# A change to a kernel

A Trainium2 kernel in raw Bass. Each change is traced through the code before it is run; then its result is given, and at the end why.

## The inputs

From the reference program:

~~~python
kernel_name = 'mk_seq_postln_d1_jaxref_r4_b59cee'
_drawn_inputs = setup_inputs
def setup_inputs(seed: int=0):
    np.random.seed(seed)
    _w = jnp.asarray
    def _L0_attn_setup():
        import jax, jax.numpy as jnp
        import numpy as np
        IN_FEATURES = 512
        HEAD_NUM = 64
        D = IN_FEATURES // HEAD_NUM
        SCALE = float(np.sqrt(D))
        key = jax.random.key(seed)
        ks = jax.random.split(key, 9)
        F = IN_FEATURES
        x = jax.random.normal(ks[0], (4, 256, F), dtype=jnp.float32)
        w = lambda k: jax.random.normal(k, (F, F), dtype=jnp.float32) * 0.02
        b = lambda k: jax.random.normal(k, (F,), dtype=jnp.float32) * 0.01
        return {'x': x, 'Wq': w(ks[1]), 'bq': b(ks[2]), 'Wk': w(ks[3]), 'bk': b(ks[4]), 'Wv': w(ks[5]), 'bv': b(ks[6]), 'Wo': w(ks[7]), 'bo': b(ks[8])}
    _L0_attn_in = _L0_attn_setup()
    def _L0_ffn_setup():
        import jax, jax.numpy as jnp
        import numpy as np
        TOPK = 6
        CAP = 256
        ROUTE_SCALE = 1.0
        key = jax.random.key(seed)
        k = jax.random.split(key, 6)
        B, T, C = (2, 512, 512)
        E, H, HS = (64, 64, 128)
        std = 0.01
        return {'x': jax.random.normal(k[0], (B, T, C), jnp.float32), 'w_gate': jax.random.normal(k[1], (C, E), jnp.float32) * std, 'w_shared_up': jax.random.normal(k[2], (C, 2 * HS), jnp.float32) * std, 'w_shared_down': jax.random.normal(k[3], (HS, C), jnp.float32) * std, 'w_up': jax.random.normal(k[4], (E, C, 2 * H), jnp.float32) * std, 'w_down': jax.random.normal(k[5], (E, H, C), jnp.float32) * std}
    _L0_ffn_in = _L0_ffn_setup()
    _d = {'L0_attn_x': _L0_attn_in['x'], 'L0_attn_Wq': _L0_attn_in['Wq'], 'L0_attn_bq': _L0_attn_in['bq'], 'L0_attn_Wk': _L0_attn_in['Wk'], 'L0_attn_bk': _L0_attn_in['bk'], 'L0_attn_Wv': _L0_attn_in['Wv'], 'L0_attn_bv': _L0_attn_in['bv'], 'L0_attn_Wo': _L0_attn_in['Wo'], 'L0_attn_bo': _L0_attn_in['bo'], 'L0_ffn_w_gate': _L0_ffn_in['w_gate'], 'L0_ffn_w_shared_up': _L0_ffn_in['w_shared_up'], 'L0_ffn_w_shared_down': _L0_ffn_in['w_shared_down'], 'L0_ffn_w_up': _L0_ffn_in['w_up'], 'L0_ffn_w_down': _L0_ffn_in['w_down']}
    _x0 = _d['L0_attn_x']
    _d['L0_attn_x'] = jax.random.normal(jax.random.fold_in(jax.random.key(seed), 1), (1, 2048, 512), dtype=_x0.dtype)
    del _x0
    return _d
def setup_inputs(seed=0):
    import zlib
    import numpy as np
    out = dict(_drawn_inputs(seed))
    spreads = {}
    factors = {'L0_attn_Wq': 8.0,
     'L0_attn_bq': 8.0,
     'L0_attn_Wk': 8.0,
     'L0_attn_bk': 8.0,
     'L0_attn_Wv': 7.693,
     'L0_attn_bv': 8.0,
     'L0_attn_Wo': 6.288,
     'L0_attn_bo': 5.907,
     'L0_ffn_w_gate': 8.0,
     'L0_ffn_w_shared_up': 8.0,
     'L0_ffn_w_shared_down': 8.0,
     'L0_ffn_w_up': 8.0,
     'L0_ffn_w_down': 8.0}
    for name, (base, spread) in spreads.items():
        noise = np.random.default_rng([zlib.crc32(name.encode()), seed]).standard_normal(out[name].shape)
        drawn = base * np.exp(spread * noise) if base else spread * noise
        out[name] = jnp.asarray(drawn.astype(out[name].dtype))
    for name, factor in factors.items():
        out[name] = (out[name] * factor).astype(out[name].dtype)
    return out
~~~

## The kernel

This version passes the check below. Parts that the changes do not touch are left out, as marked.

~~~python
from contextlib import ExitStack
import numpy as np
import concourse.bass as bass
from concourse import mybir
F32 = mybir.dt.float32
F32R = mybir.dt.float32r
BF16 = mybir.dt.bfloat16
U32 = mybir.dt.uint32
ALU = mybir.AluOpType
ACT = mybir.ActivationFunctionType
AX = mybir.AxisListType
P = 128
BANK = 512
# ... lines 14 to 20 left out
def side_step(jobs):
    for job in jobs[:]:
        if next(job, "over") == "over":
            jobs.remove(job)
def build(nc, x, x_t, Wq, bq, Wk, bk, Wv, bv, Wo, bo, w_gate, w_sup, w_sdown, w_up, w_down, out):
    _, T, C = x.shape
    D = 64
    H = C // D
    SCALE = float(np.sqrt(8.0))
    E = w_gate.shape[2]
    HE = w_down.shape[1]
    HS = w_sdown.shape[0]
    KC = C // P
    TOPK, CAP, EPS = 6, 256, 1e-5
    NT = T // P
    QC = 256
    QT = QC // P
    NCH = T // QC
    HALF = T // 2
    KT4 = T // P // 4
    SKIP = 1 << 17
    WITH = C + TOPK
# ... lines 43 to 45 left out
    with ctx:
        def sb(name, shape, dt=F32, stack=ctx):
            return stack.enter_context(nc.sbuf_tensor(name, shape, dt))
        def sem(name):
            return ctx.enter_context(nc.semaphore(name))
# ... lines 51 to 59 left out
        pv_acc = ctx.enter_context(nc.psum_tensor("pv_acc", [P, BANK], F32))
        misc = ctx.enter_context(nc.psum_tensor("misc", [P, BANK], F32))
        ident = sb("ident", [P, P])
# ... lines 63 to 66 left out
        code_of = sb("code_of", [P, E], U32)
        att = ExitStack()
        rows_first = ExitStack()
        x_raw = [sb(f"x_raw{i}", [P, KC, BANK], F32, rows_first) for i in range(2)]
# ... lines 71 to 81 stand in the diff
        q_hi.append(sb("q_hi1", [P, 2 * BANK], F32R, early))
        q_lo.append(sb("q_lo1", [P, 2 * BANK], F32R, early))
        x_lo = sb("x_lo", [P, NT, KC, P], F32R, early)
        early.close()
        v_all = sb("v_all", [P, NT, C], F32, att)
        p_over_x = [sb(f"p_t1{u}", [P, 4, QC], F32, att) for u in range(4)]
        sb("unused", [P, 4 * BANK * 2], F32, att)
# ... lines 89 to 91 left out
        before = sb("before", [P, P], BF16, att)
        ones_bf = sb("ones_bf", [P, P], BF16, att)
        iota_e = sb("iota_e", [P, E], F32, att)
        count_so_far = sb("count_so_far", [P, E], BF16, att)
        row_min = sb("row_min", [P, 2, QT, 2], F32, att)
        row_sum = sb("row_sum", [P, 2, QT, 2], F32, att)
        row_inv = sb("row_inv", [P, QT], F32, att)
# ... lines 99 to 114 stand in the diff
        moments = sb("moments", [P, 18], F32, att)
        stats = (moments[:, 0:6], moments[:, 6:12])
        mean_var, rstd = (moments[:, 12:14], moments[:, 14:16]), (moments[:, 16:17], moments[:, 17:18])
        class Routing:
            def __init__(self, name):
                small = sb(f"small{name}", [P, 1 + 4 * TOPK], F32, att)
# ... lines 121 to 126 left out
                self.picked = sb(f"picked{name}", [P, E], BF16, att)
# ... lines 128 to 130 left out
                    "p (k e) -> p k e", e=E)
        routings = [Routing(name) for name in ("", "_late")]
        routings[0].over_turned(x1_t)
        scat = [sb(f"scat{j}", [P, TOPK], U32, att) for j in range(2)]
        moved.append(sb("moved1", [P, QC], F32, att))
        feats.append(sb("feats1", [P, H // 2, QC], F32, att))
        inv_all = [sb(f"inv_all{i}", [P, QC], F32, att) for i in range(2)]
        resid += [sb(f"resid{i}", [P, WITH], F32, att) for i in range(QT, 2 * QT)]
        att.close()
        NB, NY, NU, DEFER = 8, 4, 4, 3
        late = ExitStack()
        rows_all = sb("rows_all", [P, NB, 2, WITH])
        rows = [rows_all[:, i, :, :] for i in range(NB)]
        sup_w = sb("sup_w", [P, KC, 2 * HS])
        sdown_w = sb("sdown_w", [HS, C])
# ... lines 146 to 148 left out
        rows_behind = [sb(f"rows_behind_{part}", [P, KC, CAP], F32R, behind) for part in ("hi", "lo")]
# ... lines 150 to 177 left out
        NG, BY_PE = 7, 3
# ... lines 179 to 185 left out
        p_k, p_q, p_v = (sem(f"pe_{n}") for n in ("k", "q", "v"))
        p_scores, p_turned, p_pv = (sem(f"pe_{n}") for n in ("scores", "turned", "pv"))
        p_proj, p_x1t, p_gate, p_rank = (sem(f"pe_{n}") for n in ("proj", "x1_turned", "gate", "rank"))
        p_flip, p_up, p_down = (sem(f"pe_{n}") for n in ("rows_turned", "up", "down"))
        a_xhi, a_whi, a_khi, a_qhi = (sem(f"act_{n}") for n in ("x_hi", "w_hi", "k_hi", "q_hi"))
        a_exp, a_pt, a_acc = (sem(f"act_{n}") for n in ("exp", "p_turned", "acc"))
        a_x1t, a_score = sem("act_x1_turned"), sem("act_score")
        a_suphi, a_rhi, a_uphi, a_gate, a_y = (sem(f"act_{n}") for n in ("sup_hi", "rows_hi", "up_hi", "gate", "y"))
        v_xlo, v_wlo, v_klo, v_qlo, v_vadd = (sem(f"dve_{n}") for n in ("x_lo", "w_lo", "k_lo", "q_lo", "v_add"))
        v_min, v_pt, v_sum, v_inv = (sem(f"dve_{n}") for n in ("min", "p_turned", "sum", "inverse"))
# ... lines 196 to 203 left out
        d_bias, d_bv, d_once, d_wo, d_zero, d_sup = (sem(f"dma_{n}") for n in (
            "bias", "bv", "once", "wo", "zero", "sup"))
        d_qst, d_q = [sem(f"dma_q_store{i}") for i in range(2)], [sem(f"dma_q{i}") for i in range(2)]
# ... lines 207 to 211 left out
        SH = NT // 2 - DEFER
# ... lines 213 to 223 left out
        STEPS, LAG = 4, 6
        LAST = NCH * H * STEPS
        NS = NT // 2
        V_LATE = 2
# ... lines 228 to 234 left out
        def flips_at(n):
            if SH - 3 <= n < SH:
                return range(SH, SH + 3) if n == SH - 1 else range(0)
# ... lines 238 to 246 stand in the diff
            if 0 <= n < SH:
                takes += [("down", n)]
            takes += [("down", i) for i in outputs_at(n)]
        for kind in ("flip", "up", "down"):
            takes += [(kind, NI + d) for d in range(DEFER)]
        place_of = {take: i for i, take in enumerate(takes)}
        def slot_of_take(*take):
            return slots[place_of[take] % 3]
        def wait_bank(e, take, bank):
            if place_of[take] < 3:
                return
            kind, n = takes[place_of[take] - 3]
            if kind == "k":
                e.wait_ge(v_klo, 2 * n + 2)
            elif kind == "q":
                e.wait_ge(v_qlo, n + 1)
            elif kind == "v":
                e.wait_ge(v_vadd, n + 1)
            elif kind == "scores":
                e.wait_ge(v_min, n + 1)
            elif kind == "turn":
                e.wait_ge((a_pt, v_pt)[bank], n + 1)
            elif kind == "flip":
                e.wait_ge(v_rlo, n + 1)
            elif kind == "part":
                e.wait_ge(v_part, 2)
            elif kind == "up":
                e.wait_ge(v_hid, n + 1)
            elif n < SH or n >= NI:
                e.wait_ge(v_base, n + 1 if n < SH else n - E + 1)
            else:
                y_made(e, n - SH)
# ... lines 279 to 313 left out
        AHEAD, K_ROUTE, END = NB - 1, 16, NCH - 1
# ... lines 315 to 317 left out
        def prologue_over(e):
            e.wait_ge(p_v, NS)
            e.wait_ge(v_vadd, NS)
            e.wait_ge(g_const, 5)
            e.wait_ge(d_once, 32)
            for g in range(2):
                e.wait_ge(d_qst[g], 32 * (H // 2))
# ... lines 325 to 327 left out
        def attention_over(e):
            e.wait_ge(p_scores, LAST)
            e.wait_ge(p_pv, NCH * H)
        def head_out(e, m):
            if m % 2:
                e.wait_ge(d_feats, 16 * (m // 2 + 1))
            else:
# ... lines 335 to 342 stand in the diff
            return rows[NS - 1][:, j, :] if c == END else resid[c % 2 * QT + j][:, :]
        def rows_of_chunk(c, j):
            return sent_of_chunk(c, j)[:, 0:C]
# ... lines 346 to 371 left out
        def load_rows(e, n):
            b = rows_of_item(n)
            if n >= NI:
# ... lines 375 to 377 left out
                e.dma_start(rows[b][:, :, 0:C], x1_rows[group_of(n)]).then_inc(d_r[b], 16)
# ... lines 379 to 384 left out
            else:
                head_used(e, keys_under_rows(n))
                e.wait_ge(d_st, 16 * (NT - 4))
                e.dma_start(rows[b][:, :, 0:C], x1_rows[n]).then_inc(d_r[b], 16)
        def up_w(g):
            return up_pairs[g // 2 % NP][:, g % 2, :, :]
        def load_up(e, pair):
            b = pair % NP
            if pair >= NP:
                for g in (2 * (pair - NP), 2 * (pair - NP) + 1):
                    e.wait_ge(a_uphi, g + 1)
                    low_made(e, g)
            elif pair >= NB // 2:
                attention_over(e)
                if pair == 10:
                    e.wait_ge(p_proj, 2 * NCH)
                if 11 <= pair < 13:
                    e.wait_ge(p_proj, 2 * NCH)
                    for j in range(2):
                        e.wait_ge(d_scat[j], 16 * TOPK * END)
                    e.wait_ge(d_st, 16 * (NT - 4))
# ... lines 406 to 423 left out
        LAST_TILE, BESIDE, PIECES = NT - 1, NT - 4, 3
# ... lines 425 to 441 left out
        def sync(e):
            def load_x(i):
                g, ks = x_piece(i)
                e.dma_start(x_raw[g][:, ks, :], x_t[:, ks, g * BANK:(g + 1) * BANK]).then_inc(d_x[i], 16)
            def load_w(i):
                m, ks = w_piece(i)
                e.dma_start(w_raw[m][:, ks, :], (Wk, Wq, Wv)[m][:, ks, :]).then_inc(d_w[i], 16)
            for i in range(KC):
# ... lines 450 to 456 stand in the diff
            load_w(KC)
            e.dma_start(bv_all, bv.partition_broadcast(P)).then_inc(d_bv, 16)
            load_w(KC + 1)
# ... lines 460 to 465 left out
            e.dma_start(zero_hbm.rearrange("p (u n) -> p u n", n=ZW), zeros[:, :].unsqueeze(1).to_broadcast(
                [P, 2 * WITH // ZW, ZW])).then_inc(d_fill, 16)
# ... lines 468 to 477 left out
            def load_q(m):
                c, h = divmod(m, H)
                if m >= 2:
                    e.wait_ge(p_scores, 4 * (m - 2) + 4)
                src = q_hbm[h // 2, :, (h % 2) * D:(h % 2 + 1) * D, c * QC:(c + 1) * QC].rearrange("s c q -> c s q")
                for half in (slice(0, D), slice(D, P)):
                    e.dma_start(q_stack[m % 2][half, :, :].bitcast(F32), src).then_inc(d_q[m % 2], 16)
            for g in range(2):
                e.wait_ge(d_qst[g], 32 * (H // 2))
# ... lines 487 to 490 left out
            def store_x1(t, j):
                e.wait_ge(v_norm, t + 1)
                e.dma_start(x1_hbm[t * P:(t + 1) * P, :], resid[t % (2 * QT)][:, 0:C]).then_inc(
# ... lines 494 to 501 left out
            def load_resid(c, j):
                if c == END:
                    head_used(e, keys_under_rows(NS - 1))
                elif c >= 2:
                    e.wait_ge(d_scat[j], 16 * TOPK * (c - 1))
# ... lines 507 to 523 stand in the diff
                        e.dma_start(wo_last[half, :], Wo[D:P, KC - 1, :]).then_inc(d_wo_last, 16)
                elif s in (33, 35, 37):
                    load_up(e, (s - 33) // 2)
            def store_inverse(m):
# ... lines 528 to 531 left out
            def spread_inverse(m):
# ... lines 533 to 535 left out
                e.dma_start(inv_all[m % 2][0:D, :],
                            inv_hbm[m % 2].rearrange("p j -> (p j)").partition_broadcast(D)).then_inc(d_spread, 16)
            jobs = []
            for s in range(LAST + LAG + 4):
                mj, uj = divmod(s - LAG - 2, STEPS)
                if mj >= 0 and uj == STEPS - 1 and mj < LAST_HEAD:
# ... lines 542 to 544 left out
                    e.dma_start(moved[mj % 2][0:D, :], acc[D:P, :]).then_inc(d_moved, 16)
                mf, uf = divmod(s - LAG - 4, STEPS)
                if mf >= 0 and uf == STEPS - 1 and mf % 2 and mf < LAST_HEAD:
                    e.wait_ge(g_scaled, mf + 1)
                    e.dma_start(feats_of(mf // H)[D:P, (mf % H) // 2, :], moved[1][0:D, :]).then_inc(d_feats, 16)
# ... lines 550 to 756 left out
        def scalar(e):
            def split_weights(i):
                m, ks = w_piece(i)
# ... lines 760 to 766 stand in the diff
                e.activation(x_hi[:, 4 * g:4 * g + 4, ks, :].rearrange("p t k q -> p k t q"),
                             x_raw[g][:, ks, :].rearrange("p k (t q) -> p k t q", t=4), ACT.Copy).then_inc(a_xhi, 1)
            for i in range(KC):
# ... lines 770 to 772 left out
            e.wait_ge(d_bias, 32)
            for n in range(8):
                g, pair = divmod(n, H // 2)
# ... lines 776 to 786 stand in the diff
                    split_weights(KC)
            split_weights(KC + 1)
            for n in range(8):
                pair, g = divmod(n, 2)
# ... lines 791 to 793 left out
                e.activation(q_hi[g][:, :], slot_of_take("q", n)[:, :], ACT.Identity,
                             bias=bias_q[:, pair:pair + 1]).then_inc(a_qhi, 1)
            constants_in(e)
            def flip_x1(c, j):
# ... lines 798 to 802 left out
                e.activation(routing_of(c, j).x1_t[:, :, :], bank_of(c, j)[:, :].rearrange("p (k q) -> p k q", k=KC),
                             ACT.Copy).then_inc(a_x1t, 1)
# ... lines 805 to 829 left out
            for s in range(LAST + LAG + 4):
                r = s - LAG
                m, u = divmod(r, STEPS)
                mj, uj = divmod(r - 2, STEPS)
                if mj >= 0 and uj == STEPS - 1:
                    e.wait_ge(p_pv, mj + 1)
# ... lines 836 to 847 stand in the diff
                    jobs.append(chunk_end(mv // H))
                if s == LAST + 4:
                    e.wait_ge(d_sup, 32)
                    head_used(e, H - 1)
                    e.activation(sup_hi[:, :, :], sup_w[:, :, :], ACT.Copy).then_inc(a_suphi, 1)
                if 3 <= s < LAST + 3:
                    me, ue = divmod(s - 3, STEPS)
                    half, j = divmod(ue, QT)
                    e.wait_ge(v_min, 4 * me + 2 + j + 1)
                    keys = prob[:, me % 2, j, half * HALF:(half + 1) * HALF]
                    e.activation(keys, keys, ACT.Exp, bias=row_min[:, me % 2, j, 1:2], scale=-1.0,
                                 accum_out=row_sum[:, me % 2, j, half:half + 1]).then_inc(a_exp, 1)
# ... lines 860 to 863 left out
            for n in range(-LEAD, NI + 1):
                for f in flips_at(n):
# ... lines 866 to 868 left out
                    e.activation(rows_hi[f % LEAD][:, :, :],
                                 slot_of_take("flip", f)[:, :].rearrange("p (k q) -> p k q", k=KC),
                                 ACT.Copy).then_inc(a_rhi, 1)
# ... lines 872 to 933 left out
        def up_parts(n):
            if n < SH or n >= NI:
                bank = slot_of_take("up", n)
                return HS, bank[:, CAP:2 * CAP], bank[:, 0:CAP], hid[n % 2][:, :]
            pair, odd = divmod(n - SH, 2)
            bank = (pv_acc, misc)[odd]
            return HE, bank[0:HE, 0:CAP], bank[HE:2 * HE, 0:CAP], hid[pair % 2][odd * HE:(odd + 1) * HE, :]
        def vector(e):
# ... lines 942 to 948 stand in the diff
                four = slice(4 * g, 4 * g + 4)
                e.wait_ge(a_xhi, i + 1)
                e.tensor_tensor(x_lo[:, four, ks, :].rearrange("p t k q -> p k t q"),
                                x_raw[g][:, ks, :].rearrange("p k (t q) -> p k t q", t=4),
                                x_hi[:, four, ks, :].bitcast(F32).rearrange("p t k q -> p k t q"),
                                ALU.subtract).then_inc(v_xlo, 1)
            for i in range(KC):
                split_weights(i)
                split_x(i)
            split_x(KC)
# ... lines 959 to 971 stand in the diff
                    split_weights(KC)
            split_weights(KC + 1)
            for n in range(8):
                pair, g = divmod(n, 2)
                e.wait_ge(a_qhi, n + 1)
                e.scalar_tensor_tensor(
                    out=q_lo[g][:, :], in0=slot_of_take("q", n)[:, :], scalar=bias_q[:, pair:pair + 1],
                    in1=q_hi[g][:, :].bitcast(F32), op0=ALU.add, op1=ALU.subtract).then_inc(v_qlo, 1)
            e.wait_ge(d_bv, 16)
            def add_v(g):
                e.wait_ge(p_v, g + 1)
                if g == NS // 2:
                    for i in range(2):
                        e.wait_ge(d_qst[i], 32 * (H // 2))
                e.tensor_tensor(v_all[:, 2 * g:2 * g + 2, :],
                                slot_of_take("v", g)[:, :].rearrange("p (t n) -> p t n", t=2),
                                bv_all.unsqueeze(1).to_broadcast([P, 2, C]), ALU.add).then_inc(v_vadd, 1)
# ... lines 989 to 991 left out
            def add_resid(c, j):
# ... lines 993 to 995 left out
                e.tensor_tensor(to, bank_of(c, j)[:, :], to, ALU.add).then_inc(v_resid, 1)
            def add_part(j):
                bank = slot_of_take("part", 0)[:, 0:C] if j else misc[:, :]
# ... lines 999 to 1021 left out
            def score_experts(c, j):
                own, done, at = routing_of(c, j), v_route[j], K_ROUTE * c
# ... lines 1024 to 1027 left out
            def choose(c, j):
                own, done, at = routing_of(c, j), v_route[j], K_ROUTE * c
# ... lines 1030 to 1035 left out
            def mark(c, j):
                own, done, at = routing_of(c, j), v_route[j], K_ROUTE * c
# ... lines 1038 to 1042 left out
            def mark_any(c, j):
                own, done, at = routing_of(c, j), v_route[j], K_ROUTE * c
# ... lines 1045 to 1059 left out
            def find_place(c, j):
                own, done, at = routing_of(c, j), v_route[j], K_ROUTE * c
                e.wait_ge(done, at + 8)
                e.tensor_reduce(own.place[:, :], own.onehot[:, :, :], AX.X, ALU.add).then_inc(done, 1)
            def find_slots(c, j):
                own, done, at = routing_of(c, j), v_route[j], K_ROUTE * c
# ... lines 1066 to 1073 left out
            def sum_top(c, j):
                own, done, at = routing_of(c, j), v_route[j], K_ROUTE * c
# ... lines 1076 to 1078 left out
            def share(c, j):
                own, done, at = routing_of(c, j), v_route[j], K_ROUTE * c
# ... lines 1081 to 1135 left out
                yield from to(P1 + 30)
            jobs = []
            for s in range(LAST + LAG + 4):
# ... lines 1139 to 1150 stand in the diff
                if s == LAST + 5:
                    e.wait_ge(a_suphi, 1)
                    e.tensor_tensor(sup_lo[:, :, :], sup_w[:, :, :], sup_hi[:, :, :].bitcast(F32),
                                    ALU.subtract).then_inc(v_suplo, 1)
                if s < LAST:
                    ms, us = divmod(s, STEPS)
                    half, j = divmod(us, QT)
                    e.wait_ge(p_scores, s + 1)
                    if ms >= 2:
                        e.wait_ge(p_turned, 2 * ((ms - 2) * 4 + 2 * half + 1) + 2)
# ... lines 1161 to 1163 left out
                    e.tensor_scalar(
                        prob[:, ms % 2, j, half * HALF:(half + 1) * HALF], slot_of_take("scores", s)[:, :],
                        -1.0 / SCALE, first, ALU.mult, ALU.min,
                        accum_out=row_min[:, ms % 2, j, half:half + 1]).then_inc(v_min, 1)
                if s < V_LATE:
                    add_v(NS - V_LATE + s)
                if 0 <= r < LAST and u == 1:
                    e.wait_ge(a_exp, 4 * m + 4)
                    if m:
                        e.wait_ge(d_inv, 16 * m)
                    e.tensor_tensor(row_inv[:, :], row_sum[:, m % 2, :, 0], row_sum[:, m % 2, :, 1],
                                    ALU.add).then_inc(v_sum, 1)
# ... lines 1176 to 1258 left out
            for n, part in enumerate(FINAL):
# ... lines 1260 to 1272 left out
                e.tensor_scalar(f_mv[:, tiles, 1], f_mv[:, tiles, 1], EPS, None, ALU.add).then_inc(v_fin, 1)
                if LAST_TILE in part:
                    e.wait_ge(g_froot, 2 * n + 1)
                    e.tensor_scalar(base[:, LAST_TILE, :], base[:, LAST_TILE, :], f_mv[:, LAST_TILE, 0:1],
                                    f_rstd[:, LAST_TILE:LAST_TILE + 1], ALU.subtract, ALU.mult).then_inc(v_last, 1)
                else:
                    e.tensor_scalar(f_shift[:, tiles], f_mv[:, tiles, 0], -1.0, None, ALU.mult).then_inc(v_fin, 1)
        def tensor(e):
            def three_products(dst, weights, moving, done=None, first=lambda k: None):
                for k in range(KC):
                    first(k)
                    for n, (a, b) in enumerate(((0, 0), (0, 1), (1, 0))):
                        made = e.matmul(dst, weights[a](k), moving[b](k), start=(k, n) == (0, 0),
                                        stop=(k, n) == (KC - 1, 2))
                if done is not None:
                    made.then_inc(done, 1)
            def project(name, n, g, pair, w, halves=(0, 1)):
                slot = slot_of_take(name, n)
                wait_bank(e, (name, n), 0)
                def operands(k):
                    if (name, n, half) == ("k", 0, 0):
                        e.wait_ge(v_wlo, k + 1)
# ... lines 1295 to 1302 stand in the diff
                                   [lambda k: x_hi[:, four, k, :], lambda k: x_lo[:, four, k, :]],
                                   (p_k if name == "k" else p_q) if half else None, operands)
            for half in range(2):
                for n in range(3):
                    project("k", n, 0, n, 0, (half,))
# ... lines 1308 to 1312 left out
            e.wait_ge(v_wlo, KC + 2)
            def make_v(g):
                wait_bank(e, ("v", g), 0)
# ... lines 1316 to 1322 stand in the diff
            misc_read, late_read = [], [(a_acc, NCH * H)]
            def reads_of(c, j):
                return late_read if c == END and j else misc_read
# ... lines 1326 to 1328 left out
            def out_project(c, j):
# ... lines 1330 to 1333 left out
                for k in range(KC):
                    made = e.matmul(bank_of(c, j)[:, :], feats_of(c)[:, k, j * P:(j + 1) * P], wo_sb[:, k, :],
                                    start=k == 0, stop=k == KC - 1)
                made.then_inc(p_proj, 1)
# ... lines 1338 to 1340 left out
            def project_pairs(j):
                e.wait_ge(d_wo, 16)
                head_out(e, LAST_HEAD - 2)
                if j:
                    wait_bank(e, ("part", 0), 0)
# ... lines 1346 to 1361 left out
            def turn_x1(c, j):
                e.wait_ge(v_norm, 2 * c + j + 1)
                wait_misc(reads_of(c, j))
                for k in range(KC):
                    made = e.transpose(bank_of(c, j)[:, k * P:(k + 1) * P], rows_of_chunk(c, j)[:, k * P:(k + 1) * P],
# ... lines 1367 to 1369 left out
            def gate_scores(c, j):
                wait_misc(reads_of(c, j))
                for k in range(KC):
                    made = e.matmul(bank_of(c, j)[:, 0:E], routing_of(c, j).x1_t[:, k, :], wg_sb[:, k, :],
# ... lines 1374 to 1376 left out
            def rank(c, j):
                bank = bank_of(c, j)
# ... lines 1379 to 1402 left out
            def chunk_end(c):
# ... lines 1404 to 1408 left out
                for j, start in ((0, P0), (1, P1)):
                    yield from to(start + 1)
                    turn_x1(c, j)
                    yield from to(start + 3)
                    gate_scores(c, j)
# ... lines 1414 to 1449 stand in the diff
                    if m == 0:
                        e.wait_ge(v_vadd, NS)
                    else:
                        e.wait_ge(a_acc, m)
                    for kt in range(NT):
                        if kt % 4 == 0:
                            e.wait_ge(a_pt, STEPS * m + kt // 4 + 1)
                        elif kt % 4 == 2:
                            e.wait_ge(v_pt, STEPS * m + kt // 4 + 1)
                        half = slice(kt % 2 * D, (kt % 2 + 1) * D)
                        made = e.matmul(pv_acc[half, 0:QC], v_all[:, kt, m % H * D:(m % H + 1) * D],
                                        p_t[m % 2][kt // 4][:, kt % 4, :], start=kt < 2, stop=kt >= NT - 2)
                    made.then_inc(p_pv, 1)
# ... lines 1463 to 1466 left out
            def flip(f):
                view = slot_of_take("flip", f)[:, :].rearrange("p (k t q) -> p k t q", k=KC, t=2)
# ... lines 1469 to 1474 left out
                for k in range(KC):
                    for t in range(2):
                        made = e.transpose(view[:, k, t, :], rows[rows_of_item(f)][:, t, k * P:(k + 1) * P], ident[:, :])
# ... lines 1478 to 1480 left out
            def shared_up(i, b):
# ... lines 1482 to 1485 left out
                for half in range(2):
                    cols = slice(half * HS, (half + 1) * HS)
# ... lines 1488 to 1500 left out
            def shared_down(n):
                slot = slot_of_take("down", n)
# ... lines 1503 to 1505 left out
                for t in range(2):
                    made = e.matmul(slot[:, t * BANK:(t + 1) * BANK], hid[n % 2][:, t * P:(t + 1) * P],
                                    sdown_w[:, :], start=True, stop=True)
                made.then_inc(p_down, 1)
            def expert_down(items):
# ... lines 1511 to 1516 left out
                for t in range(2):
                    for i in items:
                        at = slice((i - SH) % 2 * HE, ((i - SH) % 2 + 1) * HE)
                        made = e.matmul(slot_of_take("down", i)[:, t * BANK:(t + 1) * BANK],
# ... lines 1521 to 1550 left out
            for u in range(NT):
# ... lines 1552 to 1555 left out
                for i, k in enumerate(by_pe(u)):
                    got_in(e, u, k)
                    e.wait_ge(a_diag, diag_before(u) + i + 1)
                    made = e.matmul(comb(u), diag(u, i), got[u % NG][:, k, :], start=i == 0 and u >= BESIDE,
                                    stop=k == by_pe(u)[-1])
                made.then_inc(p_comb, 1)
# ... lines 1562 to 1573 left out
def kernel(**inputs):
# ... lines 1575 to 1578 left out
    def by_partition(w):
        return np.moveaxis(w.reshape(w.shape[:-2] + (-1, P, w.shape[-1])), -3, -2)
    def pass_in(name, a):
        a = np.ascontiguousarray(a)
        arrays[name] = a
# ... lines 1584 to 1593 stand in the diff
        if name == "L0_attn_x":
            pass_in("in_x_turned", by_partition(a[0].T))
    for i, (shape, dtype) in enumerate(_OUTS):
        dt = mybir.dt.from_np(np.dtype(dtype))
# ... lines 1598 to 1601 left out
~~~

## The check

Each version is built for the chip and then run in the instruction-level simulator with its race detector on. The run must end, and the outputs must be finite and agree with the reference within bounds. A version can fail by a data race, a semaphore race, a deadlock, NaN or inf, wrong values, a read of memory that it has not written, or a refusal by the build. The simulator fills memory that was never written with NaN and refuses most reads of bytes that still belong to an earlier tile. The race detector takes semaphore waits and drains, with what follows from them, as order. Queue order serves between TensorE's matmuls and transposes, except in the row-tile case below; on another engine it does not order a compute instruction's write after an earlier compute instruction's read, whatever the distance. It also counts as data races, when nothing orders them, two engines on one PSUM bank and 32-partition quadrant, reads included; two matmuls from different row tiles of one tiling mode into one bank and quadrant; and two Pool instructions in which different Q7 cores both read or both write the same 16 partitions, the cores being counted from each operand's start partition. A wait on an engine's compute instruction covers its earlier compute instructions. Most reads of SBUF or PSUM bytes last written under another tensor's name are refused, padding included.

## Change 1, to the kernel above

~~~diff
--- before.py
+++ after.py
@@ -71,11 +71,11 @@
         x_gap = sb("x_gap", [P, 4, T], F32, rows_first)
         x_raw += [sb(f"x_raw{i}", [P, KC, BANK], F32, rows_first) for i in range(2, 4)]
         rows_first.close()
-        k_stack = sb("k_stack", [P, H, T], F32R, att)
+        k_rows = sb("k_rows", [P, H, 2, 2, BANK], F32R, att)
         early = ExitStack()
         w_raw = [None] + [sb(f"w_raw{i}", [P, KC, C], F32, early) for i in (1, 2)]
         raw_k = ExitStack()
-        w_raw[0] = sb("w_raw0", [P, KC, C], F32, raw_k)
+        w_raw[0] = sb("w_raw0", [P, KC, C + D], F32, raw_k)
         raw_k.close()
         q_hi = [sb("q_hi0", [P, 2 * BANK], F32R, early)]
         q_lo = [sb("q_lo0", [P, 2 * BANK], F32R, early)]
@@ -99,16 +99,16 @@
         pro = ExitStack()
         x_hi = sb("x_hi", [P, NT, KC, P], F32R, pro)
         w_hi, w_lo = [None] * 2, [None] * 2
-        w_hi[0], w_lo[0] = (sb(name, [P, KC, C], F32R, pro) for name in ("w_hi0", "w_lo0"))
+        w_hi[0], w_lo[0] = (sb(name, [P, KC, C + D], F32R, pro) for name in ("w_hi0", "w_lo0"))
         w_hi[1], w_lo[1] = (sb(name, [P, KC, C], F32R, pro) for name in ("w_hi1", "w_lo1"))
-        bias_k = sb("bias_k", [P, KC], F32, pro)
+        bias_k = sb("bias_k", [P, 2, KC], F32, pro)
         bias_q = sb("bias_q", [P, KC], F32, pro)
         pro.close()
         prob = sb("prob", [P, 2, QT, T], F32, att)
         p_t = [[sb(f"p_t0{u}", [P, 4, QC], F32, att) for u in range(4)], p_over_x]
-        q_stack = [sb(f"q_stack{i}", [P, 2, QC], F32R, att) for i in range(2)]
         acc = sb("acc", [P, QC], F32, att)
         moved = [sb("moved0", [P, QC], F32, att)]
+        q_stack = [sb(f"q_stack{i}", [P, 2, QC], F32R, att) for i in range(2)]
         feats = [sb("feats0", [P, H // 2, QC], F32, att)]
         resid = [sb(f"resid{i}", [P, WITH], F32, att) for i in range(QT)]
         x1_t = sb("x1_t", [P, KC, P], F32, att)
@@ -238,9 +238,10 @@
             return range(n + LEAD, min(n + LEAD + 1, NI))
         takes = [("k", n) for n in range(8)]
         takes += [("q", n) for n in range(8)] + [("v", g) for g in range(NS - V_LATE)]
-        for s in range(LAST + LAG):
-            takes += ([("turn", s - LAG)] if s >= LAG else []) + ([("scores", s)] if s < LAST else [])
-            takes += [("v", NS - V_LATE + s)] if s < V_LATE else []
+        for s in range(0, LAST + LAG, 2):
+            takes += [("turn", s - LAG), ("turn", s - LAG + 1)] if s >= LAG else []
+            takes += [("scores", s), ("scores", s + 1)] if s < LAST else []
+            takes += [("v", NS - V_LATE + s), ("v", NS - V_LATE + s + 1)] if s < V_LATE else []
         takes += [("part", 0)]
         for n in range(-LEAD, NI + 1):
             takes += [("flip", f) for f in flips_at(n)] + ([("up", n + 1)] if 0 <= n + 1 < SH else [])
@@ -335,8 +336,15 @@
                 e.wait_ge(g_scaled, m + 1)
         def feats_of(c):
             return feats[c % 2]
+        def width_of(m):
+            return C + D if m == 0 else C
+        def keys_of(h, half, bank):
+            p, odd = divmod(h, 2)
+            place = 2 * p if bank == 0 else 2 * p + 1 if odd else 2 * ((p - 1) % (H // 2)) + 1
+            rows_at = slice(D, P) if odd != bank else slice(0, D)
+            return rows_at, [k_rows[rows_at, place, part, half, :] for part in range(2)]
         def keys_under_rows(n):
-            return (2 * (n + 1) * WITH - 1) // T
+            return min((2 * (n + 1) * WITH - 1) // T + 1, H - 1)
         def head_used(e, h):
             e.wait_ge(p_scores, (END * H + h) * STEPS + STEPS)
         def sent_of_chunk(c, j):
@@ -450,7 +458,7 @@
                 load_w(i)
                 load_x(i)
             load_x(KC)
-            e.dma_start(bias_k[:, :], bk).then_inc(d_bias, 16)
+            e.dma_start(bias_k[:, :, :], bk).then_inc(d_bias, 16)
             e.dma_start(bias_q[:, :], bq).then_inc(d_bias, 16)
             load_x(KC + 1)
             load_x(KC + 2)
@@ -507,17 +515,17 @@
                     e.wait_ge(d_st, 16 * 2 * (c - 1))
                 e.dma_start(rows_of_chunk(c, j), x_tiles[c * QT + j]).then_inc(d_resid[j], 16)
             def load_for_shared(s):
-                if s in (10, 14, 18):
-                    for n in range((s - 10) // 2, min((s - 10) // 2 + 2, SH - 1)):
+                if s in (14, 18, 22):
+                    for n in range((s - 14) // 2, min((s - 14) // 2 + 2, SH - 1)):
                         load_rows(e, n)
-                elif s == 23:
+                elif s == 27:
                     for j in range(QT):
                         load_resid(END, j)
-                elif s == 24:
-                    head_used(e, 4)
+                elif s == 25:
+                    head_used(e, 5)
                     e.dma_start(sup_w[:, :, :], w_sup[:, :, :]).then_inc(d_sup, 16)
                     e.dma_start(sdown_w[:, :], w_sdown).then_inc(d_sup, 16)
-                elif s == 26:
+                elif s == 29:
                     e.wait_ge(d_scat[0], 16 * TOPK * (END - 1))
                     e.wait_ge(d_st, 16 * (NT - 4))
                     for half in (slice(0, D), slice(D, P)):
@@ -760,7 +768,8 @@
                 e.wait_ge(d_w[i], 16)
                 if m == 2:
                     e.wait_ge(p_k, 8)
-                e.activation(w_hi[m % 2][:, ks, :], w_raw[m][:, ks, :], ACT.Copy).then_inc(a_whi, 1)
+                cols = slice(0, width_of(m))
+                e.activation(w_hi[m % 2][:, ks, cols], w_raw[m][:, ks, :], ACT.Copy).then_inc(a_whi, 1)
             def split_x(i):
                 g, ks = x_piece(i)
                 e.wait_ge(d_x[i], 16)
@@ -776,11 +785,10 @@
                 e.wait_ge(p_k, n + 1)
                 if n == 3:
                     e.wait_ge(v_xlo, KC + 3)
-                for odd in range(2):
-                    hi = slice(odd * D, (odd + 1) * D)
-                    e.activation(k_stack[hi, 2 * pair + odd, g * 2 * BANK:(g + 1) * 2 * BANK],
-                                 slot_of_take("k", n)[hi, :], ACT.Identity,
-                                 bias=bias_k[hi, pair:pair + 1]).then_inc(a_khi, 1)
+                for bank in range(2):
+                    e.activation(k_rows[:, 2 * pair + bank, 0, g, :],
+                                 slot_of_take("k", n)[:, bank * BANK:(bank + 1) * BANK], ACT.Identity,
+                                 bias=bias_k[:, bank, pair:pair + 1]).then_inc(a_khi, 1)
                 if n < 2:
                     split_x(KC + 1 + n)
                 if n == 4:
@@ -836,12 +844,13 @@
                     if mj:
                         e.wait_ge(g_join, mj)
                     e.activation(acc[:, :], pv_acc[:, 0:QC], ACT.Copy).then_inc(a_acc, 1)
-                if 0 <= r < LAST:
-                    view = slot_of_take("turn", r)[:, :].rearrange("p (t q) -> p t q", t=4)
+                if 0 <= r < LAST and r % 2 == 0:
                     if m >= 2:
                         e.wait_ge(p_pv, m - 1)
-                    e.wait_ge(p_turned, 2 * r + 1)
-                    e.activation(p_t[m % 2][u][:, 0:2, :], view[:, 0:2, :], ACT.Copy).then_inc(a_pt, 1)
+                    for i in range(2):
+                        view = slot_of_take("turn", r + i)[:, :].rearrange("p (t q) -> p t q", t=4)
+                        e.wait_ge(p_turned, 2 * (r + i) + 1)
+                        e.activation(p_t[m % 2][u + i][:, 0:2, :], view[:, 0:2, :], ACT.Copy).then_inc(a_pt, 1)
                 side_step(jobs)
                 mv, uv = divmod(s - LAG - 1, STEPS)
                 if mv >= 0 and uv == STEPS - 1 and mv % H == H - 1 and mv // H < END:
@@ -942,7 +951,8 @@
             def split_weights(i):
                 m, ks = w_piece(i)
                 e.wait_ge(a_whi, i + 1)
-                e.tensor_tensor(w_lo[m % 2][:, ks, :], w_raw[m][:, ks, :], w_hi[m % 2][:, ks, :].bitcast(F32),
+                cols = slice(0, width_of(m))
+                e.tensor_tensor(w_lo[m % 2][:, ks, cols], w_raw[m][:, ks, :], w_hi[m % 2][:, ks, cols].bitcast(F32),
                                 ALU.subtract).then_inc(v_wlo, 1)
             def split_x(i):
                 g, ks = x_piece(i)
@@ -959,13 +969,13 @@
             e.wait_ge(d_bias, 32)
             for n in range(8):
                 g, pair = divmod(n, H // 2)
-                tok = slice(g * 2 * BANK, (g + 1) * 2 * BANK)
-                for odd in range(2):
-                    h, hi, lo = 2 * pair + odd, slice(odd * D, (odd + 1) * D), slice((1 - odd) * D, (2 - odd) * D)
-                    e.wait_ge(a_khi, 2 * n + odd + 1)
+                for bank in range(2):
+                    e.wait_ge(a_khi, 2 * n + bank + 1)
                     e.scalar_tensor_tensor(
-                        out=k_stack[lo, h, tok], in0=slot_of_take("k", n)[hi, :], scalar=bias_k[hi, pair:pair + 1],
-                        in1=k_stack[hi, h, tok].bitcast(F32), op0=ALU.add, op1=ALU.subtract).then_inc(v_klo, 1)
+                        out=k_rows[:, 2 * pair + bank, 1, g, :],
+                        in0=slot_of_take("k", n)[:, bank * BANK:(bank + 1) * BANK],
+                        scalar=bias_k[:, bank, pair:pair + 1], in1=k_rows[:, 2 * pair + bank, 0, g, :].bitcast(F32),
+                        op0=ALU.add, op1=ALU.subtract).then_inc(v_klo, 1)
                 if n < 2:
                     split_x(KC + 1 + n)
                 if n == 4:
@@ -1139,12 +1149,13 @@
                 side_step(jobs)
                 r = s - LAG
                 m, u = divmod(r, STEPS)
-                if 0 <= r < LAST:
-                    view = slot_of_take("turn", r)[:, :].rearrange("p (t q) -> p t q", t=4)
+                if 0 <= r < LAST and r % 2 == 0:
                     if m >= 2:
                         e.wait_ge(p_pv, m - 1)
-                    e.wait_ge(p_turned, 2 * r + 2)
-                    e.tensor_copy(p_t[m % 2][u][:, 2:4, :], view[:, 2:4, :]).then_inc(v_pt, 1)
+                    for i in range(2):
+                        view = slot_of_take("turn", r + i)[:, :].rearrange("p (t q) -> p t q", t=4)
+                        e.wait_ge(p_turned, 2 * (r + i) + 2)
+                        e.tensor_copy(p_t[m % 2][u + i][:, 2:4, :], view[:, 2:4, :]).then_inc(v_pt, 1)
                 mv, uv = divmod(s - LAG - 1, STEPS)
                 if mv >= 0 and uv == STEPS - 1 and mv % H == H - 1 and mv // H < END:
                     jobs.append(chunk_end(mv // H))
@@ -1295,8 +1306,9 @@
                         e.wait_ge(v_xlo, k + 1)
                     elif k == 0:
                         e.wait_ge(v_xlo, KC + 2 * g + half)
-                cols = slice(pair * P, (pair + 1) * P)
                 for half in halves:
+                    first_col = pair * P + (half * D if name == "k" else 0)
+                    cols = slice(first_col, first_col + P)
                     four = slice((2 * g + half) * 4, (2 * g + half + 1) * 4)
                     dst = slot[:, half * BANK:(half + 1) * BANK].rearrange("p (t q) -> p t q", t=4)
                     three_products(dst, [lambda k: w_hi[w][:, k, cols], lambda k: w_lo[w][:, k, cols]],
@@ -1316,7 +1328,7 @@
                 for t in range(2):
                     three_products(slot_of_take("v", g)[:, t * BANK:(t + 1) * BANK],
                                    [lambda k: x_hi[:, 2 * g + t, k, :], lambda k: x_lo[:, 2 * g + t, k, :]],
-                                   [lambda k: w_hi[0][:, k, :], lambda k: w_lo[0][:, k, :]], p_v if t else None)
+                                   [lambda k: w_hi[0][:, k, 0:C], lambda k: w_lo[0][:, k, 0:C]], p_v if t else None)
             for g in range(NS - V_LATE):
                 make_v(g)
             constants_in(e)
@@ -1414,36 +1426,45 @@
                     yield from to(start + 14)
                     rank(c, j)
                 yield from to(P1 + 30)
+            def turn(r):
+                m, u = divmod(r, STEPS)
+                view = slot_of_take("turn", r)[:, :].rearrange("p (t q) -> p t q", t=4)
+                wait_bank(e, ("turn", r), 0)
+                wait_bank(e, ("turn", r), 1)
+                e.wait_ge(a_exp, 4 * m + 2 * (u // 2) + 2)
+                for t in range(4):
+                    for j in range(QT):
+                        made = e.transpose(view[:, t, j * P:(j + 1) * P],
+                                           prob[:, m % 2, j, (4 * u + t) * P:(4 * u + t + 1) * P], ident[:, :])
+                    if t % 2:
+                        made.then_inc(p_turned, 1)
+            def score(s):
+                m, u = divmod(s, STEPS)
+                half, j = divmod(u, QT)
+                slot, qs = slot_of_take("scores", s), q_stack[m % 2]
+                e.wait_ge(d_q[m % 2], 32 * (m // 2 + 1))
+                for n in range(2):
+                    wait_bank(e, ("scores", s), n)
+                for i, (of_q, of_k) in enumerate(((0, 0), (0, 1), (1, 0))):
+                    for n in range(2):
+                        at, keys = keys_of(m % H, half, n)
+                        made = e.matmul(slot[:, n * BANK:(n + 1) * BANK], qs[at, of_q, j * P:(j + 1) * P], keys[of_k],
+                                        start=i == 0, stop=i == 2)
+                made.then_inc(p_scores, 1)
             jobs = []
             for s in range(LAST + LAG + 4):
                 r = s - LAG
                 m, u = divmod(r, STEPS)
-                if 0 <= r < LAST:
-                    view = slot_of_take("turn", r)[:, :].rearrange("p (t q) -> p t q", t=4)
-                    wait_bank(e, ("turn", r), 0)
-                    wait_bank(e, ("turn", r), 1)
-                    e.wait_ge(a_exp, 4 * m + 2 * (u // 2) + 2)
-                    for t in range(4):
-                        for j in range(QT):
-                            made = e.transpose(view[:, t, j * P:(j + 1) * P],
-                                               prob[:, m % 2, j, (4 * u + t) * P:(4 * u + t + 1) * P], ident[:, :])
-                        if t % 2:
-                            made.then_inc(p_turned, 1)
-                if s < LAST:
-                    ms, us = divmod(s, STEPS)
-                    half, j = divmod(us, QT)
-                    slot, qs = slot_of_take("scores", s), q_stack[ms % 2]
-                    e.wait_ge(d_q[ms % 2], 32 * (ms // 2 + 1))
-                    for n in range(2):
-                        wait_bank(e, ("scores", s), n)
-                        keys = slice(half * HALF + n * BANK, half * HALF + (n + 1) * BANK)
-                        for part in range(2):
-                            made = e.matmul(slot[:, n * BANK:(n + 1) * BANK], qs[:, part, j * P:(j + 1) * P],
-                                            k_stack[:, ms % H, keys], start=part == 0, stop=part == 1)
-                    made.then_inc(p_scores, 1)
+                if 0 <= r < LAST and r % 2 == 0:
+                    turn(r)
+                    turn(r + 1)
+                side_step(jobs)
+                if s < LAST and s % 2 == 0:
+                    score(s)
+                    score(s + 1)
                     if s < V_LATE:
                         make_v(NS - V_LATE + s)
-                side_step(jobs)
+                        make_v(NS - V_LATE + s + 1)
                 if s == LAST + 5:
                     project_pairs(0)
                 if 0 <= r < LAST and u == STEPS - 1:
@@ -1584,10 +1605,14 @@
         args.append(nc.dram_tensor(name, a.shape, mybir.dt.from_np(a.dtype), kind="ExternalInput").ap())
     for name in _INS:
         a = np.asarray(inputs[name])
-        if name in ("L0_attn_bq", "L0_attn_bk"):
+        if name == "L0_attn_bq":
             a = a.reshape(-1, P).T
+        elif name == "L0_attn_bk":
+            a = np.stack([a.reshape(-1, P).T, np.roll(a, -P // 2).reshape(-1, P).T], 1)
         elif name in _BLOCKED:
             a = by_partition(a)
+            if name == "L0_attn_Wk":
+                a = np.concatenate([a, a[..., :P // 2]], -1)
             if name == "L0_ffn_w_up":
                 a = np.moveaxis(a.reshape((-1, 2) + a.shape[1:]), 1, 2)
         pass_in(f"in_{name}", a)
~~~

### Trace

1. Hunks in order.
- `k_stack` becomes `k_rows [P,H,2,2,BANK]`; `w_raw0`, `w_hi0` and `w_lo0` widen to 576 columns.
- `bias_k` becomes `[P,2,KC]`; `q_stack` moves behind `acc` and `moved0`.
- `takes` are listed in pairs. `width_of` and `keys_of` are new; `keys_under_rows` gains +1, clipped at 7.
- Sync: the bias DMA, and steps 14/18/22, 27, 25 and 29 with `head_used(e, 5)`.
- ACT and DVE: weight splits by `cols`, K evacuation by bank, turn copies in pairs.
- PE: K columns shift by D for half 1, V reads `0:C`, `turn` and `score` come in pairs, `side_step` goes between them, and scores use 64-row operands.
- Host: rolled bias, and Wk extended by its first 64 columns.

2. Which head lies where? H = 8. For pair p, bank 0 uses columns 128p..128p+127: head 2p on partitions 0-63, head 2p+1 on 64-127. Bank 1 uses `first_col` = 128p+64: head 2p+1 low, head 2p+2 high. Pair 3 reads columns 448..575, and 512..575 are the copy of head 0.
- `keys_of(0,·,1)`: p=0, even, place 2*((-1)%4)+1 = 7, rows 64-127: head 0.
- `keys_of(3,·,0)`: place 2, high rows: head 3. `keys_of(3,·,1)`: place 3, low rows: head 3.
- `keys_of(6,·,1)`: place 5, high rows: head 6.

Tokens are g*1024 + bank*512, matching `half` and n. `np.roll(a, -64)` puts a[i+64] at i, and the stack has shape (128,2,4). The mapping is right.

3. Are the products right? `load_q` fills both partition halves with q hi/lo. The three pairs give hi·hi, hi·lo and lo·hi. The dropped lo·lo is of the size that `three_products` already drops. Start is at i=0 and stop at i=2 for each n, one group per bank, so no group clears the other's bits.

4. Row tiles. Bank 0 and bank 1 of a slot come from row groups 0 and 64, in different banks, so the PSUM page's rule about two row tiles in one bank is kept within one score. Across reuse, head h+1 swaps tiles, so is there a wait between? Each `score` calls `wait_bank` for both banks before its first matmul, and the earlier occupant was read under `v_vadd`, `v_min`, `a_pt` or `v_pt`. `p_scores` sits on the last matmul; the TensorE page says matmuls complete in program order, and the check accepts that cover. Operands `[64,128]` and `[64,512]`, both F32R, start at partition 0 or 64 together: legal.

5. K evacuation. ACT reads bank 0, then bank 1, and DVE waits `2n + bank + 1`. DVE on bank 0 can meet ACT only on bank 1 or a later slot. The next PE write waits `v_klo >= 2n+2`. Counts stay at 16.

Bytes: `x_raw0,1` hold 0-16K, the gap 16-48K, `x_raw2,3` 48-64K. Places are 8K each, so n=0 writes over `x_raw0,1`, both split before `p_k` = 1. n=3 writes 48-64K after `v_xlo >= KC+3`. Every place is written before the scores: q2 waits on k7, `v_klo >= 16`.

6. Widened `w_raw0`: behind the two raw weights (16K) it covers 16-25K. `q_hi0` is 16-20K, `q_lo0` 20-24K, and `q_hi1` 24-28K is newly overlapped. `q_hi1` is written after `p_q`, behind all K products, which needed every `v_wlo` of Wk. `x_lo` still starts at 32K. That overlap is ordered.

7. The `pro` region: x_hi 0-32K, w_hi0 32-41K, w_lo0 41-50K, w_hi1 50-58K, w_lo1 58-66K, then biases. On top: prob 0-32K, p_t0 32-48K, acc 48-49K, moved0 49-50K, q_stack 50-54K, feats0 54-58K. Could the first `q_stack` DMA hit V weights still being read by `make_v(7)`? It begins at 50K, over w_hi1, and sync waits for every `d_qst`, so the Q products are finished. `acc` comes after `p_pv`, behind the late V products. p_t0 is written after `p_turned`, also behind them. Resid0 still lies over w_lo1. Small tensors at 64-66K now overlie w_lo1; the printed ones are used after the prologue.

prob: item 0 overlays x_hi tiles 0-7, while the late V products read tiles 12-15, at 24-32K. Those bytes are prob buffer 1, j=1, first written at s=5 under `p_scores`, after `make_v(7)` on PE.

8. Slots at the start: ..., v3, v4, v5, S0, S1, v6, v7, S2, S3, S4, S5, T0, T1, S6, S7. v6 waits on v5, v7 on S0, S2 on S1, S3 on v6, T0 on S3, T1 on S4, S6 on S5, S7 on T0. PE issues in exactly this order. DVE does min 0, add v6, min 1, add v7: all reachable. V waits only with bank argument 0, but neither predecessor is a turn.

9. Middle trip, s even, r = s-6. T_r needs copies of r-1 (ACT and DVE step s-2) and `a_exp` of index r+1 = s-5 (ACT step s-2). T_{r+1} needs min s-2. S_s needs min s-1, at DVE step s-1, whose score was issued at PE step s-2. S_{s+1} needs both copies of T_r at step s, and these wait for turns already issued. Exp at ACT step s needs min up to s-1. DVE's `a_exp >= 4m+4` at step 4m+7 is met by ACT step 4m+6. PV at step 4m+9 needs copies from step 4m+8 and `a_acc` from step 4m+7. No cycle.

10. Side jobs. DVE's `side_step` precedes its turn copies, and S_{s+1} needs those copies. PE's `side_step` now precedes `score(s)`, so a DVE job waiting for PE's step-s job is served. A PE job at even s that waited for DVE job s+1 would hang. The waits inside the DVE job and P0/P1 are left out, so this stays a residual risk.

11. Tail: the last pair is s=260, T254 and T255. T252 waits on S255, T253 on T250, T254 on T251, T255 on T252. `part` waits on T253 bank 0 and uses bank 0 only. The take count is unchanged, so later slots keep their places. `p_t` reuse keeps `p_pv >= m-1`; u and u+1 share one m.

12. Rows over keys. Place i is last read by head i+1 (place 7 by head 7), which the new +1 states. Rows 0..3 give heads 1, 2, 2, 3, ending at local scores 8, 12, 12, 16, against steps 14 and 18. Row 7 gives 5, i.e. 24, against 27. `sup_w` and `sdown_w` end at 39296 bytes if they follow `rows_all` directly, inside place 4, whose last head is 5: `head_used(e, 5)`. `load_up` starts at 33, after head 7; its first-pairs branch is left out.

13. Weight splits: m=2 writes columns 0:512 of `w_hi[0]` after `p_k >= 8`, and V reads `0:C`. Shapes of DMA, ACT and DVE operands match for widths 576 and 512.

14. Weighing: no printed line yields a fault. The riskiest new access is the `q_stack` load over former weights, closed by the `d_qst` waits and the move to 50K; next are the row-tiled scores, closed by `wait_bank` on both banks. What remains is the unseen side jobs. The forecast is a pass.

Verdict before the run: it passes the check (chance of passing: 80 in 100).

### Result

The version failed with a data race.

~~~text
RaceCondition: Single-core race (core 0)
WRITE(up_pair9) without proper synchronization with prior op READ(acc) which is PE instruction #5385, but this WRITE is only synchronized with PE instructions through #5383. The current op is SDMA packets on HWDGE queue of SP (qSPDynamicHW) engines 0,1,2,3,4,5,6,7,8,9,10,11,12,13,14,15 (#546 on engine 0).
Prior Instruction I-16673 :  PE Matmult wait:S[act_acc]>=64 out=[dt.float32@pv_acc_set:[[512, 128], [1, 512]]] in=[dt.float32@resid2_set:[[518, 128], [1, 512]], dt.float32@acc_set:[[256, 128], [1, 128]]] start_tensor_calc=True stop_tensor_calc=True tile_size=(128, 128) tile_position=(0, 0)  update:S[pe_proj]++1
Current Instruction I-1147 :  SP DMACopy wait:S[pe_pv]>=64 out=[dt.float32@up_pair9_set:[[1024, 128], [1, 1024]]] in=[dt.float32@in_L0_ffn_w_up_set+1179648:[[1024, 128], [1, 1024]]] queue=qSPDynamicHW mode=Copy oob_is_err=True cce_op=AluOpType.bypass single_packet=False ant_dge_precooked=True  update:S[dma_up9]+=16
~~~

## Trying a fix

The SP load of `up_pair9` overwrites `acc` after waiting `S[pe_pv]>=64`, which covers PE only through #5383. PE #5385, a matmul reading `acc` and updating `pe_proj`, comes later. Change 1 moved `q_stack` (4K) behind `acc` and `moved0`, so `acc` fell from 52-53K to 48-49K and `moved0` to 49-50K in the region of step 7. Pair 9 formerly met `q_stack`, finished with the scores, so `attention_over` served; `load_up` adds the `p_proj` wait only from pair 10, likely where `acc` lay. Pair 9 must also wait for `p_proj >= 2 * NCH`, past both halves' last projections. Moving `q_stack` back would put its first load over `w_lo0`, still read by the late V products. Pairs 10 to 12 already carry this wait.

~~~diff
--- before.py
+++ after.py
@@ -405,5 +405,5 @@
             elif pair >= NB // 2:
                 attention_over(e)
-                if pair == 10:
+                if pair in (9, 10):
                     e.wait_ge(p_proj, 2 * NCH)
                 if 11 <= pair < 13:
~~~

With `p_proj >= 2 * NCH`, pair 9 follows PE's last reads of `acc`, under the same waits that pair 10 had while it likely covered `acc` and `moved0`. No count or size changes. The new risk is a deadlock if SP still owes the last projection a DMA queued after pair 9; the printed feature moves stand in the loop before it, so that is unlikely. A later load or write over the moved tensors, in left-out lines, could still race. Chance of passing: 82 in 100.

The patched version passed the check.

The run confirms that the wait removes the race and brings no deadlock; it was not run on a chip. The wait cures the fault and keeps the whole change, giving up the overlap of pair 9's load with the last projections. The place of pair 9's load relative to the printed feature moves, and what pairs 9 and 10 covered before, are guesses at left-out lines. No printed line shows another place to mend.

## Why change 1 failed

The rule is that an overwrite by a DMA needs a semaphore chain from another engine's last compute use of the bytes; a count reached by an earlier instruction does not serve. `attention_over(e)` says that the scores and the products of the probabilities with V are done; the projection in the message also writes `pv_acc`, but its count is `p_proj`. ACT's copy into `acc`, and the projection that reads it, come after that. Before the change the address of `acc` kept it clear of pair 9. A chip could be harmed (not run): `w_up` bytes can replace `acc` before the projection.

The trace in hindsight. Step 7 computed `acc` at 48-49K but tested the moved bytes only against the prologue. Step 12 turned to `load_up`, remarked that its first-pairs branch is left out, and never compared the printed branch for later pairs with the new layout. Step 14 then ranked `q_stack` first, looking again only at its prologue side. Its claim that only the unseen side jobs remained was false: the late reuse of the bytes of `acc` was still unchecked.

The declaration of the pairs is not printed, but their place can be bounded if they lie in sequence, each 4K as the message shows for pair 9, and the old waits were sufficient and not idle. Pair 10 does not wait for `d_scat`, so it ends by 58K, where `resid0` starts. Pair 9 needed no `p_proj` with `acc` at 52K, so it ended by 52K. Pair 9 therefore starts by 48K, and as the message shows it reaches the new `acc`; the patched version's one wait serves it. The side-job risk of step 10 did not show up in either run.

To carry over. When a change reorders SBUF tensors, check each moved tensor against the buffers that later reuse its bytes as well as the earlier ones; a wait tied to one index, such as `pair == 10`, guards a fixed address range and does not follow the tensor.
